# A change to a kernel

A Trainium2 kernel in Tile for eight cores. Each change is traced through the code before it is run; then its result is given, and at the end why.

## The inputs

From the reference program:

~~~python
kernel_name = 'mk_adj_resnorm_d2_adj_r2_981c21'
_drawn_inputs = setup_float32
def setup_float32(seed: int=0):
    np.random.seed(seed)
    _w = jnp.asarray
    def _rec_inputs():
        import jax
        import jax.numpy as jnp
        _gk = jax.random.key(0)
        x = -0.0002928 + 1 * jax.random.normal(jax.random.fold_in(_gk, 1), (4096, 256), jnp.float32)
        _a = jax.random.bernoulli(jax.random.fold_in(_gk, 2), 0.00195312, (4096, 4096))
        _a = jnp.logical_or(_a, jnp.eye(4096, dtype=bool))
        _af = _a.astype(jnp.float32)
        _af = _af * jax.random.uniform(jax.random.fold_in(_gk, 3), (4096, 4096), jnp.float32, 0.05, 1)
        adj = _af
        return (x, adj)
    x, adj = _rec_inputs()
    def _L0_gnn_setup():
        import jax, jax.numpy as jnp
        import numpy as np
        N_NODES = 4096
        DIM = 256
        key = jax.random.key(0)
        k1, k2, k3, k4 = jax.random.split(key, 4)
        x = jax.random.normal(k1, (N_NODES, DIM), dtype=jnp.float32)
        adj = jax.random.uniform(k2, (N_NODES, N_NODES), dtype=jnp.float32)
        bound = 1.0 / np.sqrt(DIM)
        W = jax.random.uniform(k3, (DIM, DIM), minval=-bound, maxval=bound, dtype=jnp.float32)
        b = jax.random.uniform(k4, (DIM,), minval=-bound, maxval=bound, dtype=jnp.float32)
        return {'x': x, 'adj': adj, 'W': W, 'b': b}
    _L0_gnn_all = _L0_gnn_setup()
    _L0_gnn_in = {k: v for k, v in _L0_gnn_all.items() if k in ('W', 'b')}
    del _L0_gnn_all
    def _L1_gnn_setup():
        import jax, jax.numpy as jnp
        import numpy as np
        N = 4096
        D = 256
        key = jax.random.key(0)
        ks = jax.random.split(key, 6)
        s = 1.0 / np.sqrt(D)
        return {'x': jax.random.normal(ks[0], (N, D), jnp.float32), 'spatial_encoding': jax.random.normal(ks[1], (N, N), jnp.float32), 'edge_encoding': jax.random.normal(ks[2], (N, N), jnp.float32), 'Wq': jax.random.normal(ks[3], (D, D), jnp.float32) * s, 'bq': jnp.zeros((D,), jnp.float32), 'Wk': jax.random.normal(ks[4], (D, D), jnp.float32) * s, 'bk': jnp.zeros((D,), jnp.float32), 'Wv': jax.random.normal(ks[5], (D, D), jnp.float32) * s, 'bv': jnp.zeros((D,), jnp.float32)}
    _L1_gnn_all = _L1_gnn_setup()
    _L1_gnn_in = {k: v for k, v in _L1_gnn_all.items() if k in ('Wq', 'bq', 'Wk', 'bk', 'Wv', 'bv')}
    del _L1_gnn_all
    return {'x': x, 'adj': adj, 'L0_gnn_W': _L0_gnn_in['W'], 'L0_gnn_b': _L0_gnn_in['b'], 'L1_gnn_Wq': _L1_gnn_in['Wq'], 'L1_gnn_bq': _L1_gnn_in['bq'], 'L1_gnn_Wk': _L1_gnn_in['Wk'], 'L1_gnn_bk': _L1_gnn_in['bk'], 'L1_gnn_Wv': _L1_gnn_in['Wv'], 'L1_gnn_bv': _L1_gnn_in['bv']}
def setup_float32(seed=0):
    import zlib
    import numpy as np
    out = dict(_drawn_inputs(seed))
    spreads = {'L1_gnn_bq': (0.0, 0.8), 'L1_gnn_bk': (0.0, 0.8), 'L1_gnn_bv': (0.0, 0.1)}
    factors = {}
    for name, (base, spread) in spreads.items():
        noise = np.random.default_rng([zlib.crc32(name.encode()), seed]).standard_normal(out[name].shape)
        drawn = base * np.exp(spread * noise) if base else spread * noise
        out[name] = jnp.asarray(drawn.astype(out[name].dtype))
    for name, factor in factors.items():
        out[name] = (out[name] * factor).astype(out[name].dtype)
    return out
def setup_inputs():
    return {k: jnp.asarray(v).astype(jnp.bfloat16) for k, v in setup_float32(0).items()}
~~~

## The kernel

This version passes the check below.

~~~python
from concourse import bass, mybir
from concourse.masks import make_identity
BF = mybir.dt.bfloat16
F32 = mybir.dt.float32
ACT = mybir.ActivationFunctionType
ALU = mybir.AluOpType
ET = mybir.EngineType
P = 128
N = 4096
D = 256
NC = 16
NB = 4
R = 8
GW = 2 * P + D + 2
ZLO = 1e-25
ZHI = 1e30
ALL_GOOD = 0x45800000
def input_shard_spec():
    return {}
def exact_max_pass(tc, cst, G, xs, ident, adj, out, big, accp, fp):
    nc = tc.nc
    xv = xs[:].rearrange("p c e d -> p (c e d)").rearrange("p (c n) -> p c n", c=2)
    xw = xv.rearrange("p c (a r h i e) -> p c h e a r i", a=4, r=R, h=2, i=32, e=2)
    for b in range(NB):
        for c in range(2):
            nc.vector.tensor_copy(
                xw[:, c, b // 2, b % 2],
                G[b][:, :, c * P:(c + 1) * P].rearrange("p r (a i) -> p a r i", a=4))
    with tc.For_i(0, N, P) as n:
        an = fp.tile([P, N], BF, name="f_an")
        nc.sync.dma_start(out=an[:], in_=adj[bass.ds(n, P), :])
        xt = fp.tile([P, 2, P], BF, name="f_xt")
        nc.vector.tensor_copy(xt[:], xv[:, :, bass.ds(n, P)])
        pq = big.tile([P, 2, P], F32, name="bg")
        for cd in range(2):
            for c in range(2):
                nc.tensor.matmul(pq[:, cd, :], cst["M"][:, c, cd * P:(cd + 1) * P], xt[:, c, :],
                                 start=(c == 0), stop=(c == 1))
        q = fp.tile([P, 2, P], BF, name="f_q")
        for cd in range(2):
            nc.scalar.activation(q[:, cd, :], pq[:, cd, :], ACT.Identity, bias=cst["cq"][:, cd:cd + 1])
        anv = an[:].rearrange("p (a r h i e) -> p r h e a i", a=4, r=R, h=2, i=32, e=2)
        sc = fp.tile([P, NB, R, P], F32, name="f_sc")
        for kb in range(NB):
            for r4 in range(0, R, 4):
                ps = big.tile([P, 4, P], F32, name="bg")
                for c in range(2):
                    nc.tensor.matmul(ps[:], q[:, c, :], G[kb][:, r4:r4 + 4, c * P:(c + 1) * P],
                                     start=(c == 0), stop=(c == 1))
                for k in range(4):
                    nc.vector.tensor_tensor(
                        sc[:, kb, r4 + k, :].rearrange("p (a i) -> p a i", a=4),
                        ps[:, k, :].rearrange("p (a i) -> p a i", a=4),
                        anv[:, r4 + k, kb // 2, kb % 2], ALU.add)
        m = fp.tile([P, 1], F32, name="f_m")
        nc.vector.tensor_reduce(m[:], sc[:].rearrange("p b r i -> p (b r i)"), mybir.AxisListType.X, ALU.max)
        nc.vector.tensor_scalar(m[:], m[:], -2.0, None, ALU.mult)
        pr = an[:].rearrange("p (t i) -> p t i", i=P)
        nc.scalar.activation(pr, sc[:].rearrange("p b r i -> p (b r) i"), ACT.Exp, scale=2.0, bias=m[:])
        av = accp.tile([P, D + 1], F32, name="acc")
        for kb in range(NB):
            for r4 in range(0, R, 4):
                pp = big.tile([P, 4, P], BF, name="bg")
                for k in range(4):
                    nc.tensor.transpose(pp[:, k, :], pr[:, kb * R + r4 + k, :], ident[:])
                pt = fp.tile([P, 4, P], BF, name="f_pt")
                nc.vector.tensor_copy(pt[:], pp[:])
                for k in range(4):
                    nc.tensor.matmul(av[:], pt[:, k, :], G[kb][:, r4 + k, D:2 * D + 1],
                                     start=(kb == 0 and r4 == 0 and k == 0),
                                     stop=(kb == NB - 1 and r4 == 4 and k == 3))
        px = big.tile([P, D], BF, name="bg")
        for c in range(2):
            nc.tensor.transpose(px[:, c * P:(c + 1) * P], xt[:, c, :], ident[:])
        h = fp.tile([P, D], F32, name="f_h")
        nc.vector.tensor_tensor(h[:], px[:], cst["bvb"][:], ALU.add)
        rz = fp.tile([P, 1], F32, name="f_rz")
        nc.vector.reciprocal(rz[:], av[:, D:D + 1])
        nc.vector.scalar_tensor_tensor(h[:], av[:, 0:D], rz[:], h[:], ALU.mult, ALU.add)
        st = fp.tile([P, 6], F32, name="f_st")
        nc.vector.bn_stats(st[:], h[:])
        mv = fp.tile([P, 2], F32, name="f_mv")
        nc.vector.bn_aggr(mv[:], st[:])
        rs = fp.tile([P, 1], F32, name="f_rs")
        nc.vector.tensor_scalar(rs[:], mv[:, 1:2], 1e-5, None, ALU.add)
        nc.gpsimd.tensor_tensor(rs[:], rs[:], cst["mhalf"][:], ALU.pow)
        o = fp.tile([P, D], BF, name="f_o")
        nc.vector.tensor_scalar(o[:], h[:], mv[:, 0:1], rs[:], ALU.subtract, ALU.mult)
        nc.sync.dma_start(out=out[bass.ds(n, P), :], in_=o[:])
def kernel(tc, ins, outs):
    nc = tc.nc
    x, adj = ins["x"], ins["adj"]
    out = outs[0]
    pid = nc.vector.partition_id()
    with (
        tc.sbuf_pool(name="const", bufs=1) as cp,
        tc.sbuf_pool(name="work", bufs=4) as wp,
        tc.sbuf_pool(name="pt", bufs=5) as ptp,
        tc.sbuf_pool(name="fb", bufs=1) as fp,
        tc.psum_pool(name="big", bufs=4) as big,
        tc.psum_pool(name="acc", bufs=4) as accp,
    ):
        G = [cp.tile([P, R, GW], BF, name=f"G{b}") for b in range(NB)]
        O = [cp.tile([P, R, D + 2], BF, name=f"O{b}") for b in range(NB)]
        cst = {}
        with tc.collective(
            replica_groups=[list(range(8))],
            shared_outs=[g[:] for g in G] + [o[:] for o in O],
            sems=2 * NB,
        ) as cc, tc.manual_schedule(engines={ET.PE, ET.DVE, ET.Activation, ET.SP, ET.Pool}):
            xs = cp.tile([P, NC, 2, D], BF, name="xs")
            xr = x.rearrange("(a c p e) d -> a p c (e d)", a=4, c=NC, p=32, e=2)
            adr = adj.rearrange("(ai r h p e) (aj n) -> r h aj p e ai n", ai=4, r=R, h=2, p=32, e=2, aj=4)
            adr = adr[bass.ds(nc.sync.partition_id(), 1)]
            wl = {}
            ann = {}
            def load_adj(h, lo, n):
                t = cp.tile([P, 2, 4, n], BF, name=f"adjn{h}_{lo}")
                for a in range(4):
                    nc.sync.dma_start(out=t[32 * a:32 * a + 32],
                                      in_=adr[:, h, a, :, :, :, lo:lo + n].rearrange("o p e a n -> p (o e) a n"))
                ann[h, lo] = t
            def load_x(q, lo, hi):
                s = slice(lo, hi)
                for a in range(4):
                    q.dma_start(out=xs[32 * a:32 * a + 32, s].rearrange("p c e d -> p c (e d)"),
                                in_=xr[a][:, s])
            def load_w(k):
                t = cp.tile([P, 2, D], BF, name=k + "_n")
                nc.sync.dma_start(out=t[:], in_=ins[k].rearrange("(c p) d -> p c d", p=P))
                wl[k] = t
            load_x(nc.scalar, 0, 4)
            load_adj(0, 0, 256)
            ident = cp.tile([P, P], BF, name="ident")
            make_identity(nc, ident[:])
            for k in range(4, 16, 4):
                load_adj(0, 64 * k, 256)
                load_x(nc.gpsimd, k, k + 4)
            load_w("L0_gnn_W")
            load_adj(1, 0, 512)
            load_w("L1_gnn_Wv")
            load_w("L1_gnn_Wq")
            load_w("L1_gnn_Wk")
            load_adj(1, 512, 512)
            b0 = cp.tile([1, D], BF, name="b0")
            nc.gpsimd.dma_start(out=b0[:], in_=ins["L0_gnn_b"].rearrange("(o d) -> o d", o=1))
            bv = cp.tile([1, D], BF, name="bv")
            nc.gpsimd.dma_start(out=bv[:], in_=ins["L1_gnn_bv"].rearrange("(o d) -> o d", o=1))
            bq = cp.tile([P, 2], BF, name="bq")
            nc.gpsimd.dma_start(out=bq[:], in_=ins["L1_gnn_bq"].rearrange("(c p) -> p c", p=P))
            warm = cp.tile([P, 512], BF, name="warm")
            nc.vector.memset(warm[:], 0.0)
            pw = big.tile([P, 512], F32, name="bg")
            for _ in range(14):
                nc.tensor.matmul(pw[:], warm[:, 0:P], warm[:], start=True, stop=True)
            onesc = cp.tile([P, 1], BF, name="onesc")
            nc.gpsimd.memset(onesc[:], 1.0)
            ones1 = cp.tile([1, P], BF, name="ones1")
            nc.gpsimd.memset(ones1[:], 1.0)
            mhalf = cp.tile([P, 1], F32, name="mhalf")
            nc.gpsimd.memset(mhalf[:], -0.5)
            cst["mhalf"] = mhalf
            wu = cp.tile([P, 1], F32, name="wu")
            nc.scalar.activation(wu[:], mhalf[:], ACT.Exp)
            def transpose_w(name):
                w = wl[name]
                t = cp.tile([P, 2, D], BF, name=name + "_t")
                ps = big.tile([P, 2, D], BF, name="bg")
                for cd in range(2):
                    for cr in range(2):
                        nc.tensor.transpose(ps[:, cd, cr * P:(cr + 1) * P], w[:, cr, cd * P:(cd + 1) * P], ident[:])
                nc.scalar.copy(t[:], ps[:])
                return t
            AT = cp.tile([P, NC, NB, P, 2], BF, name="AT")
            AT32 = AT[:].rearrange("p c b i e -> p c b (i e)").bitcast(F32)
            qT = cp.tile([P, 2, NB, P], BF, name="qT")
            x1b = cp.tile([P, NB, D], F32, name="x1b")
            x1s = {}
            def prep_w():
                cst["wt"] = transpose_w("L0_gnn_W")
            def prep_wv():
                cst["wvt"] = transpose_w("L1_gnn_Wv")
            def prep_m():
                wq, wk = wl["L1_gnn_Wq"], wl["L1_gnn_Wk"]
                M = cp.tile([P, 2, D], BF, name="M")
                ps = big.tile([P, 2, D], F32, name="bg")
                for cd in range(2):
                    for ce in range(2):
                        nc.tensor.matmul(ps[:, cd, :], wq[:, ce, cd * P:(cd + 1) * P], wk[:, ce, :],
                                         start=(ce == 0), stop=(ce == 1))
                nc.scalar.activation(M[:], ps[:], ACT.Copy, scale=1.0 / 32.0)
                cst["M"] = M
            def prep_c():
                wk = wl["L1_gnn_Wk"]
                cq = cp.tile([P, 2], F32, name="cq")
                ps = big.tile([P, 2], F32, name="bg")
                for cd in range(2):
                    for ce in range(2):
                        nc.tensor.matmul(ps[:, cd:cd + 1], wk[:, ce, cd * P:(cd + 1) * P], bq[:, ce:ce + 1],
                                         start=(ce == 0), stop=(ce == 1))
                nc.scalar.activation(cq[:], ps[:], ACT.Copy, scale=1.0 / 32.0)
                cst["cq"] = cq
            def prep_bv():
                bvb = cp.tile([P, D], F32, name="bvb")
                ps = big.tile([P, D], F32, name="bg")
                nc.tensor.matmul(ps[:], ones1[:], bv[:], start=True, stop=True)
                nc.scalar.copy(bvb[:], ps[:])
                cst["bvb"] = bvb
            def layernorm_stats(h):
                n = h.shape[1]
                mv = wp.tile([P, n, 2], F32, name="mv")
                rs = wp.tile([P, n], F32, name="rs")
                for k in range(n):
                    st = wp.tile([P, 6], F32, name="st")
                    nc.vector.bn_stats(st[:], h[:, k])
                    nc.vector.bn_aggr(mv[:, k], st[:])
                nc.vector.tensor_scalar(rs[:], mv[:, :, 1], 1e-5, None, ALU.add)
                nc.gpsimd.tensor_tensor(rs[:], rs[:], mhalf[:].to_broadcast([P, n]), ALU.pow)
                return mv, rs
            def layernorm_apply(h, mv, rs, dst, k=0):
                nc.vector.tensor_scalar(dst, h, mv[:, k, 0:1], rs[:, k:k + 1], ALU.subtract, ALU.mult)
            def T(h, lo, n):
                for e in range(2):
                    for a in range(0, 4, 512 // n):
                        s = slice(a, a + 512 // n)
                        nc.vector.transpose(
                            out=AT32[:, lo // 64:(lo + n) // 64, 2 * h + e, :].rearrange(
                                "p c (a j) -> p a c j", a=4)[:, s],
                            in_=ann[h, lo][:, e, s, :].bitcast(F32).rearrange("p a (c j) -> p a c j", j=32))
            agg = {}
            def A(h, lo, hi):
                if lo == 0:
                    agg[h] = [accp.tile([P, 2, P], F32, name="acc") for _ in range(2)]
                for c in range(lo, hi):
                    for e in range(2):
                        for d in range(2):
                            nc.tensor.matmul(agg[h][d][:], xs[:, c, e, d * P:(d + 1) * P],
                                             AT[:, c, 2 * h:2 * h + 2, :, e],
                                             start=(c == 0 and e == 0), stop=(c == NC - 1 and e == 1))
            def chain(h):
                st = {}
                def s1():
                    at = wp.tile([P, 2, 2, P], BF, name="aggt")
                    nc.scalar.copy(at[:, 0], agg[h][0][:])
                    nc.vector.tensor_copy(at[:, 1], agg[h][1][:])
                    st["at"] = at
                def s2():
                    po = big.tile([P, 2, D], F32, name="bg")
                    for e in range(2):
                        nc.tensor.matmul(po[:, e], ones1[:], b0[:], start=True, stop=False)
                        for c in range(2):
                            nc.tensor.matmul(po[:, e], st["at"][:, c, e], cst["wt"][:, c, :],
                                             start=False, stop=(c == 1))
                    hh = wp.tile([P, 2, D], F32, name="h")
                    nc.vector.scalar_tensor_tensor(
                        hh[:].rearrange("p e d -> p (e d)"), po[:].rearrange("p e d -> p (e d)"), 0.0,
                        xs[:, bass.ds(pid * 2 + h, 1)].rearrange("p o e d -> p (o e d)"), ALU.max, ALU.add)
                    st["h"] = hh
                    st["mv"], st["rs"] = layernorm_stats(hh)
                def s3():
                    x1 = cp.tile([P, 2, D], BF, name=f"x1_{h}")
                    for e in range(2):
                        layernorm_apply(st["h"][:, e], st["mv"], st["rs"], x1[:, e], e)
                    st["x1"] = x1
                    x1s[h] = x1
                def s4():
                    send = cp.tile([P, 2, GW], BF, name=f"send{h}")
                    nc.gpsimd.memset(send[:, :, 2 * D:], 1.0)
                    px = big.tile([P, 2, D], BF, name="bg")
                    for e in range(2):
                        for c in range(2):
                            nc.tensor.transpose(px[:, e, c * P:(c + 1) * P], st["x1"][:, e, c * P:(c + 1) * P],
                                                ident[:])
                    nc.scalar.copy(send[:, :, 0:D], px[:])
                    st["send"] = send
                def s5():
                    send = st["send"]
                    pv = big.tile([P, 2, D], F32, name="bg")
                    for e in range(2):
                        for c in range(2):
                            nc.tensor.matmul(pv[:, e, :], send[:, e, c * P:(c + 1) * P], cst["wvt"][:, c, :],
                                             start=(c == 0), stop=(c == 1))
                    for e in range(2):
                        b = 2 * h + e
                        nc.scalar.copy(send[:, e, D:2 * D], pv[:, e, :])
                        cc.remote_dma_broadcast_einops(G[b][:], send[:, e], remote_sem=cc.sems[b],
                                                       repeat="R p f -> S p R f")
                        cc.wait_inc(cc.sems[b], 16, acquire=[G[b][:]])
                    pq = big.tile([P, 2, 2, P], F32, name="bg")
                    for cd in range(2):
                        for c in range(2):
                            nc.tensor.matmul(pq[:, cd], cst["M"][:, c, cd * P:(cd + 1) * P],
                                             send[:, :, c * P:(c + 1) * P], start=(c == 0), stop=(c == 1))
                    for cd in range(2):
                        nc.scalar.activation(qT[:, cd, 2 * h:2 * h + 2, :], pq[:, cd], ACT.Identity,
                                             bias=cst["cq"][:, cd:cd + 1])
                return [s1, s2, s3, s4, s5]
            acc = {}
            def attn_steps(q0, nq, blocks, first, last):
                per = 4 // nq
                groups = [(b, r) for b in blocks for r in range(0, R, per)]
                res = []
                for n, (b, r) in enumerate(groups):
                    st = {}
                    def S(b=b, r=r, st=st):
                        ps = big.tile([P, per, nq, P], F32, name="bg")
                        for k in range(per):
                            for c in range(2):
                                nc.tensor.matmul(ps[:, k], G[b][:, r + k, c * P:(c + 1) * P], qT[:, c, q0:q0 + nq, :],
                                                 start=(c == 0), stop=(c == 1))
                        c0 = r * 2 + b // 2
                        nc.vector.tensor_tensor(ps[:], ps[:], AT[:, c0:c0 + per * 2 - 1:2, q0:q0 + nq, :, b % 2],
                                                ALU.add)
                        pt = ptp.tile([P, per, nq, P], BF, name="pt")
                        nc.scalar.activation(pt[:], ps[:], ACT.Exp, scale=2.0)
                        st["pt"] = pt
                    def V(b=b, r=r, st=st, n=n):
                        if first and n == 0:
                            for q in range(nq):
                                acc[q0 + q] = accp.tile([P, D + 1], F32, name="acc")
                        for k in range(per):
                            for q in range(nq):
                                nc.tensor.matmul(acc[q0 + q][:], st["pt"][:, k, q, :], G[b][:, r + k, D:2 * D + 1],
                                                 start=(first and n == 0 and k == 0),
                                                 stop=(last and n == len(groups) - 1 and k == per - 1))
                    res.append((S, V))
                return res
            outr = out.rearrange("(a r h p e) d -> a h e p r d", a=4, r=R, h=2, p=32)
            def epilogue(qb):
                st = {}
                def e1():
                    rz = wp.tile([P, 1], F32, name="rz")
                    nc.vector.reciprocal(rz[:], acc[qb][:, D:D + 1])
                    h = wp.tile([P, 1, D], F32, name="ho")
                    nc.vector.scalar_tensor_tensor(h[:, 0], acc[qb][:, 0:D], rz[:], x1b[:, qb, :], ALU.mult, ALU.add)
                    st["h"] = h
                    st["mv"], st["rs"] = layernorm_stats(h)
                    o = wp.tile([P, D + 2], BF, name="o")
                    ok = wp.tile([P, 1], F32, name="ok")
                    nc.vector.tensor_scalar(ok[:], acc[qb][:, D:D + 1], ZLO, None, ALU.is_ge)
                    nc.vector.scalar_tensor_tensor(o[:, D:D + 2], acc[qb][:, D:D + 1].to_broadcast([P, 2]), ZHI,
                                                   ok[:].to_broadcast([P, 2]), ALU.is_le, ALU.mult)
                    st["o"] = o
                def e2():
                    o = st["o"]
                    layernorm_apply(st["h"][:, 0], st["mv"], st["rs"], o[:, 0:D])
                    cc.remote_dma_broadcast_einops(O[qb][:], o[:], remote_sem=cc.sems[NB + qb],
                                                   repeat="R p f -> S p R f")
                    cc.wait_inc(cc.sems[NB + qb], 16, acquire=[O[qb][:]])
                    for a in range(4):
                        nc.sync.dma_start(out=outr[a, qb // 2, qb % 2], in_=O[qb][32 * a:32 * a + 32, :, 0:D])
                def e3():
                    if qb == 0:
                        cst["cnt"] = accp.tile([1, R], F32, name="acc")
                    nc.tensor.matmul(cst["cnt"][:], onesc[:], O[qb][:, :, D], start=(qb == 0), stop=(qb == NB - 1))
                    if qb == NB - 1:
                        tot = cp.tile([1, 1], F32, name="tot")
                        nc.vector.tensor_reduce(tot[:], cst["cnt"][:], mybir.AxisListType.X, ALU.add)
                        cst["tot"] = tot
                return [e1, e2, e3]
            c0, c1 = chain(0), chain(1)
            T(0, 0, 256)
            T(0, 256, 256)
            T(0, 512, 256)
            T(0, 768, 256)
            for k in range(0, 16, 4):
                A(0, k, k + 4)
            prep_w()
            c0[0]()
            prep_wv()
            c0[1]()
            prep_m()
            prep_c()
            prep_bv()
            T(1, 0, 512)
            A(1, 0, 8)
            c0[2]()
            c0[3]()
            T(1, 512, 512)
            A(1, 8, 12)
            c0[4]()
            A(1, 12, 16)
            c1[0]()
            def xb():
                for b in range(NB):
                    nc.gpsimd.tensor_tensor(x1b[:, b, :], x1s[b // 2][:, b % 2], cst["bvb"][:], ALU.add)
            LA = 3
            lo, hi = (0, 1), (2, 3)
            p1 = attn_steps(0, 2, lo, True, False)
            p2 = attn_steps(2, 1, lo, True, False)
            p3 = attn_steps(3, 1, lo, True, False)
            p4 = attn_steps(0, 2, hi, False, True)
            p5 = attn_steps(2, 1, hi, False, True)
            p6 = attn_steps(3, 1, hi, False, True)
            steps = p1 + p2 + p3 + p4 + p5 + p6
            ep = [epilogue(b) for b in range(NB)]
            n4 = len(p1 + p2 + p3 + p4)
            n5 = n4 + len(p5)
            extra = {1: [c1[1]], 5: [c1[2], c1[3]], 6: [c1[4], xb],
                     n4 + LA: [ep[0][0]], n4 + LA + 1: [ep[0][1], ep[1][0]], n4 + LA + 2: [ep[1][1]],
                     n5 + LA: [ep[2][0]], n5 + LA + 1: [ep[2][1]]}
            for n in range(len(steps) + LA):
                for f in extra.get(n, []):
                    f()
                if n < len(steps):
                    steps[n][0]()
                if n >= LA:
                    steps[n - LA][1]()
            ep[3][0]()
            ep[3][1]()
            for qb in range(NB):
                ep[qb][2]()
        good = nc.values_load(cst["tot"][:].bitcast(mybir.dt.int32))
        with tc.If(good != ALL_GOOD):
            exact_max_pass(tc, cst, G, xs, ident, adj, out, big, accp, fp)
~~~

## The check

Each version is built for the chip and then run in the instruction-level simulator with its race detector on. The run must end, and the outputs must be finite and agree with the reference within bounds. A version can fail by a data race, a semaphore race, a deadlock, NaN or inf, wrong values, a read of memory that it has not written, or a refusal by the build. The simulator fills memory that was never written with NaN and refuses most reads of bytes that still belong to an earlier tile. Tile gives a tile its slot at its first write; tiles of one tag take their slots in the order in which the code first writes them, while other ready work may be reordered; a deadlock over slots is found when the kernel is built.

## Change 1, to the kernel above

~~~diff
--- before.py
+++ after.py
@@ -14,7 +14,7 @@
 GW = 2 * P + D + 2
 ZLO = 1e-25
 ZHI = 1e30
-ALL_GOOD = 0x45800000
+ALL_GOOD = 0x44800000
 def input_shard_spec():
     return {}
 def exact_max_pass(tc, cst, G, xs, ident, adj, out, big, accp, fp):
@@ -210,10 +210,13 @@
                 n = h.shape[1]
                 mv = wp.tile([P, n, 2], F32, name="mv")
                 rs = wp.tile([P, n], F32, name="rs")
+                sts = []
                 for k in range(n):
-                    st = wp.tile([P, 6], F32, name="st")
+                    st = wp.tile([P, 6], F32, name=f"st{k}")
                     nc.vector.bn_stats(st[:], h[:, k])
-                    nc.vector.bn_aggr(mv[:, k], st[:])
+                    sts.append(st)
+                for k in range(n):
+                    nc.vector.bn_aggr(mv[:, k], sts[k][:])
                 nc.vector.tensor_scalar(rs[:], mv[:, :, 1], 1e-5, None, ALU.add)
                 nc.gpsimd.tensor_tensor(rs[:], rs[:], mhalf[:].to_broadcast([P, n]), ALU.pow)
                 return mv, rs
@@ -334,13 +337,14 @@
                     h = wp.tile([P, 1, D], F32, name="ho")
                     nc.vector.scalar_tensor_tensor(h[:, 0], acc[qb][:, 0:D], rz[:], x1b[:, qb, :], ALU.mult, ALU.add)
                     st["h"] = h
-                    st["mv"], st["rs"] = layernorm_stats(h)
                     o = wp.tile([P, D + 2], BF, name="o")
                     ok = wp.tile([P, 1], F32, name="ok")
                     nc.vector.tensor_scalar(ok[:], acc[qb][:, D:D + 1], ZLO, None, ALU.is_ge)
                     nc.vector.scalar_tensor_tensor(o[:, D:D + 2], acc[qb][:, D:D + 1].to_broadcast([P, 2]), ZHI,
                                                    ok[:].to_broadcast([P, 2]), ALU.is_le, ALU.mult)
                     st["o"] = o
+                def e1b():
+                    st["mv"], st["rs"] = layernorm_stats(st["h"])
                 def e2():
                     o = st["o"]
                     layernorm_apply(st["h"][:, 0], st["mv"], st["rs"], o[:, 0:D])
@@ -350,36 +354,43 @@
                     for a in range(4):
                         nc.sync.dma_start(out=outr[a, qb // 2, qb % 2], in_=O[qb][32 * a:32 * a + 32, :, 0:D])
                 def e3():
-                    if qb == 0:
-                        cst["cnt"] = accp.tile([1, R], F32, name="acc")
-                    nc.tensor.matmul(cst["cnt"][:], onesc[:], O[qb][:, :, D], start=(qb == 0), stop=(qb == NB - 1))
+                    flag = cp.tile([P, R], BF, name=f"flag{qb}")
+                    cst["flag"] = flag if qb == 0 else cst["flag"]
+                    prev = O[0][:, :, D] if qb <= 1 else cst["flag"][:]
+                    if qb > 0:
+                        nc.vector.tensor_tensor(flag[:], prev, O[qb][:, :, D], ALU.min)
+                        cst["flag"] = flag
                     if qb == NB - 1:
+                        cnt = big.tile([1, R], F32, name="bg")
+                        nc.tensor.matmul(cnt[:], onesc[:], flag[:], start=True, stop=True)
                         tot = cp.tile([1, 1], F32, name="tot")
-                        nc.vector.tensor_reduce(tot[:], cst["cnt"][:], mybir.AxisListType.X, ALU.add)
+                        nc.vector.tensor_reduce(tot[:], cnt[:], mybir.AxisListType.X, ALU.add)
                         cst["tot"] = tot
-                return [e1, e2, e3]
+                return [e1, e1b, e2, e3]
             c0, c1 = chain(0), chain(1)
             T(0, 0, 256)
             T(0, 256, 256)
             T(0, 512, 256)
             T(0, 768, 256)
-            for k in range(0, 16, 4):
-                A(0, k, k + 4)
+            A(0, 0, 4)
+            A(0, 4, 8)
+            A(0, 8, 12)
             prep_w()
+            A(0, 12, 16)
+            T(1, 0, 512)
             c0[0]()
+            c0[1]()
             prep_wv()
-            c0[1]()
             prep_m()
             prep_c()
             prep_bv()
-            T(1, 0, 512)
             A(1, 0, 8)
             c0[2]()
             c0[3]()
             T(1, 512, 512)
-            A(1, 8, 12)
+            A(1, 8, 10)
             c0[4]()
-            A(1, 12, 16)
+            A(1, 10, 16)
             c1[0]()
             def xb():
                 for b in range(NB):
@@ -392,13 +403,13 @@
             p4 = attn_steps(0, 2, hi, False, True)
             p5 = attn_steps(2, 1, hi, False, True)
             p6 = attn_steps(3, 1, hi, False, True)
-            steps = p1 + p2 + p3 + p4 + p5 + p6
+            steps = p1 + p2 + p4 + p5 + p3 + p6
             ep = [epilogue(b) for b in range(NB)]
-            n4 = len(p1 + p2 + p3 + p4)
+            n4 = len(p1 + p2 + p4) + LA
             n5 = n4 + len(p5)
             extra = {1: [c1[1]], 5: [c1[2], c1[3]], 6: [c1[4], xb],
-                     n4 + LA: [ep[0][0]], n4 + LA + 1: [ep[0][1], ep[1][0]], n4 + LA + 2: [ep[1][1]],
-                     n5 + LA: [ep[2][0]], n5 + LA + 1: [ep[2][1]]}
+                     n4: [ep[0][0]], n4 + 1: [ep[0][1]], n4 + 2: [ep[1][0], ep[0][2]], n4 + 3: [ep[1][1]],
+                     n5 + 1: [ep[1][2]], n5 + 2: [ep[2][0]], n5 + 3: [ep[2][1]], n5 + 4: [ep[2][2]]}
             for n in range(len(steps) + LA):
                 for f in extra.get(n, []):
                     f()
@@ -408,8 +419,9 @@
                     steps[n - LA][1]()
             ep[3][0]()
             ep[3][1]()
+            ep[3][2]()
             for qb in range(NB):
-                ep[qb][2]()
+                ep[qb][3]()
         good = nc.values_load(cst["tot"][:].bitcast(mybir.dt.int32))
         with tc.If(good != ALL_GOOD):
             exact_max_pass(tc, cst, G, xs, ident, adj, out, big, accp, fp)
~~~

### Trace

1. The diff, hunk by hunk.
   - `ALL_GOOD` goes from 0x45800000 to 0x44800000.
   - `layernorm_stats`: tag `st` in pool `work` becomes `st0`/`st1`. All `bn_stats` come first, then all `bn_aggr`.
   - Epilogue: `layernorm_stats` moves from `e1` to a new `e1b`.
   - `e3`: `[P, R]` tiles `flag0..3` in `const`, a DVE `min` chain over `O[qb][:, :, D]`, and one matmul into a `bg` tile instead of four into an `acc` tile. The list gains a fourth entry.
   - Front: `prep_w` moves between A(0) pieces, `T(1, 0, 512)` moves before `c0[0]`, `c0[1]` moves before `prep_wv`, and A(1) splits at 10.
   - Attention: the order becomes p1, p2, p4, p5, p3, p6, with new `n4`, `n5` and `extra`.
   - Tail: `ep[3][2]()` is added and the last loop calls index 3.

2. The constant. 0x45800000 is 4096.0 in fp32, which is 4 query blocks × 8 cores × 128 partitions. The new flag is the minimum over the four blocks, so an all-good run sums 8 × 128 = 1024.0. That is 0x44800000. Each `cnt` column is 128 and accumulates in fp32, so the sum is exact. Any failing block makes its flag 0 through `min`, and the total falls below 1024. The constant matches.

3. `layernorm_stats` with n = 2: `st0` and `st1` are written, then `bn_aggr(mv[:, 0], sts[0])` and `bn_aggr(mv[:, 1], sts[1])` run. Would one tag have been overwritten? They have separate tags with four slots each. `st0` is used six times in total (two chains, four epilogues); use 5 takes the slot of the chain 0 tile, whose reader `bn_aggr` is far earlier on the DVE. `st1` is used twice. `mv` and `rs` also have six uses on four slots: ep 2's tiles replace chain 0's, last read in `c0[2]`, well before.

4. Space. In bytes per partition: G 32896, O 16512, xs 16384, adjn 32768, weights loaded 4096, AT 32768, qT 2048, x1b 4096, wt and wvt 2048, M 1024, bvb 1024, x1 2048, send 4112, and ident, b0, bv, warm and small tiles about 2580: about 154400. `work` is 4 × 4668 = 18672, `pt` 5120, `fb` 28204. The sum is about 206400 against about 212992 usable (208 KiB in the Trainium skill's SBUF page). The change adds 4 × 24 for `st1` and 4 × 16 for flags, or a few hundred bytes with padding. It fits.

5. `e1`, `e1b`, `e2`. `e1` sets `st["h"]` and `st["o"]`; `e1b` reads `st["h"]`; `e2` reads `st["h"]`, `st["mv"]`, `st["rs"]`, `st["o"]`. The run order must keep these. Group counts: p1 and p4 have per = 2, 2 × 4 = 8 groups; p2, p3, p5, p6 have per = 4, 2 × 2 = 4 groups. So steps = 32, `n4` = 20 + 3 = 23, `n5` = 27, and the loop runs n = 0..34.
   - n = 23: ep0 e1; 24: ep0 e1b; 25: ep1 e1 and ep0 e2; 26: ep1 e1b; 28: ep1 e2; 29: ep2 e1; 30: ep2 e1b; 31: ep2 e2. After the loop: ep3 e1, e1b, e2.
   - All keys are distinct and below 35, so no entry is lost.

6. Is `acc` finished before `e1` reads it? p4 is steps 12..19; V of step 19 runs at n = 22, and ep0 and ep1 start at n = 23 and 25. p5 is steps 20..23; V of 23 runs at n = 26, and ep2 starts at 29. p6 is steps 28..31; V of 31 runs at n = 34, and ep3 follows the loop. Every reader is emitted after its stop matmul, so Tile sees the dependence.

7. `first`/`last` per query. acc[0], acc[1]: p1 first, p4 last. acc[2]: p2 first, p5 last. acc[3]: p3 first (steps 24..27), p6 last. Each starts before it continues. Does p4 at step 12 find G[2], G[3] and qT? `c1[4]` at n = 6 emits both broadcasts, their `cc.wait_inc` and the qT writes. p2 at step 8 also follows n = 6. Every core sends those blocks before its first read of them, so no cross-core cycle appears.

8. Slots of tag `acc`: agg[0] takes two, agg[1] two, then acc[0..1], acc[2], acc[3] in first-write order. acc[0] needs agg[0] read (`c0[0]`); acc[2] and acc[3] need agg[1] read (`c1[0]`). All are earlier. The fifth-generation `cnt` tile has left this tag. p3's later start merely leaves one slot idle. No slot wait closes a loop.

9. Front order, engine by engine. PE: A(0, 0..12), transposes of W, A(0, 12..16), s2 matmuls, `prep_wv`, `prep_m`, and so on. The W transposes write a `bg` bank in the middle of agg[0]'s groups. Does `first_mm` there clear agg bits? The Trainium skill's PSUM page limits the clear to the bank written, and agg lives in `acc` banks. No harm.
   - ACT: W copy, `at[:, 0]` copy, then `wvt`, M, cq, bvb. DVE: T(0) pieces, `T(1, 0, 512)`, `at[:, 1]` copy, s2. PE's s2 waits for `at`, which waits for T(1, 0, 512), which waits only for its DMA on the SP queue. That DMA needs no later compute. No cycle.
   - `cst["wt"]` exists before `c0[1]`; `b0`, `ones1`, `mhalf` are emitted earlier.

10. Does `T(1, 0, 512)` overwrite what A(0) reads? It writes AT blocks `2 * h + e` = 2, 3 of chunks 0..7; A(0) reads blocks 0, 1. Disjoint. A(1, 8, 10) and A(1, 10, 16) follow `T(1, 512, 512)`, which fills chunks 8..15. The `c == 0` start and `c == NC - 1` stop each occur once, and the intervening `c0[4]` uses `bg` banks.

11. `bg` slots: po now precedes the `wvt` tile. po is read by the DVE op of s2, needing only xs and po. The fourth tile after it waits on that read, which depends on no later PE work. It closes.

12. `e3`. Is an unwritten flag read? At qb = 0 `flag0` is created, neither written nor read. At qb = 1 `prev` is `O[0][:, :, D]`, so flag1 = min(O0, O1). At qb = 2 `prev` is flag1, at qb = 3 flag2. The matmul reads flag3. `flag0` never takes a slot through a write; how the builder treats a tile that is never used is not shown by any line.
    Operands: `O` view is [128, 8] bf16 with step 258, both inputs in SBUF and starting at partition 0, so the quadrant hazard of the Trainium skill's VectorE page does not apply. `min` does not accumulate. `o[:, D:D + 2]` writes column D in `e1`, the broadcast fills all R slots, and `cc.wait_inc(..., acquire=[O[qb][:]])` precedes the DVE read for every qb.
    PSUM: `cnt` [1, 8] is written with start and stop and read by one DVE reduce after it.

13. Collective order: the `e2` calls remain 0, 1, 2, 3 on every core, each with its own `cc.sems[NB + qb]` raised to 16 once. Between e2(0) and e2(1) Pool may have a wait followed by the `pow` of ep1. O[0] from every core depends on nothing after its own e2(0), so that wait is met.

14. Weighing: constant, indices, slots and order all agree. The riskiest new access is the DVE read of remotely written `O[qb]`, closed by the acquiring wait in `e2`. The leftover doubt is the unused `flag0`. The forecast is that the version passes.

Verdict before the run: it passes the check (chance of passing: 86 in 100).

### Result

The version passed the check.

## Why change 1 passed

A near version read memory that it had not written, or went out of bounds:

~~~text
concourse.bass_interp.WorkerFailure: Worker process crashed during simulation: 6 (exit code 1), 7 (exit code 1)
Worker 6 raised RuntimeError: Attempt to read data for sbuf tensor O1_119 (id: 11) accessed memory that's uninitialized
(The other workers' errors are in this exception's `raised`, and on stderr.)
~~~

From that version to this one (the hunks that bear on the fault; 3 others are left out):

~~~diff
--- before.py
+++ after.py
@@ -401,12 +404,11 @@
             p5 = attn_steps(2, 1, hi, False, True)
             p6 = attn_steps(3, 1, hi, False, True)
-            steps = p1 + p2 + p3 + p4 + p5 + p6
+            steps = p1 + p2 + p4 + p5 + p3 + p6
             ep = [epilogue(b) for b in range(NB)]
-            n4 = len(p1 + p2 + p3 + p4)
+            n4 = len(p1 + p2 + p4) + LA
             n5 = n4 + len(p5)
             extra = {1: [c1[1]], 5: [c1[2], c1[3]], 6: [c1[4], xb],
-                     n4 + LA: [ep[0][0]], n4 + LA + 1: [ep[0][1]], n4 + LA + 2: [ep[1][0]], n4 + LA + 3: [ep[0][2], ep[1][1]],
-                     n4 + LA + 4: [ep[1][2]],
-                     n5 + LA: [ep[2][0]], n5 + LA + 1: [ep[2][1]], n5 + LA + 2: [ep[2][2]]}
+                     n4: [ep[0][0]], n4 + 1: [ep[0][1]], n4 + 2: [ep[1][0], ep[0][2]], n4 + 3: [ep[1][1]],
+                     n5 + 1: [ep[1][2]], n5 + 2: [ep[2][0]], n5 + 3: [ep[2][1]], n5 + 4: [ep[2][2]]}
             for n in range(len(steps) + LA):
                 for f in extra.get(n, []):
~~~

The easiest place to break is the `extra` dictionary: a Python literal with a repeated key keeps only the last value. In this version `n4` is 20 + 3 = 23 and `n5` is 27, so the epilogue keys are 23, 24, 25, 26, 28, 29, 30 and 31. All are distinct and inside 0..34, and `n5 + 1: [ep[1][2]]` calls the send of block 1.

The near version has `n4` = 24, `n5` = 28 and `LA` = 3, so `n4 + LA + 4` and `n5 + LA` are both 31. The entry `[ep[1][2]]` is replaced by `[ep[2][0]]`. Its `e2` for block 1 never runs: no broadcast into `O[1]`, no `cc.wait_inc` for it, no output DMA from it. The only reader left is `e3`; the near version's form of it is not shown, but both printed forms read `O[qb][:, :, D]`, which matches "sbuf tensor O1_119 ... uninitialized" on workers 6 and 7; the pair follows from the code, since the message names only the tensor. The deciding rule comes from the code and the language's dictionary semantics.

The kernel before the change used 27, 28, 29, 31 and 32, with no repeat. With every `e2` called, `acquire=[O[qb][:]]` makes the new DVE reads wait for 16. The near version on a chip: not run.

The trace in hindsight. Step 5 decided it: it computed the keys and found "All keys are distinct and below 35", and the recount agrees. The totals in step 4 also recount to 206400.
Step 8 is false in "fifth-generation `cnt` tile": it was the ninth `acc` tile, third user of its slot.
Step 9 is false in "waits only for its DMA": `T(1, 0, 512)` also follows the `T(0, ...)` transposes on the in-order DVE; no cycle results.
Step 13 is false in "Pool may have a wait": `cc.wait_inc` without `block_collective=True` here executes nothing and itself holds no engine; later uses of `O[qb]` wait.
The result settles the doubt in step 12 over the unused `flag0`, which rested on unseen builder behaviour: the build accepts it.

To carry over. When a change adds steps to a schedule held in a dictionary with computed keys, evaluate every key and confirm that none repeats, then confirm that each buffer's only producing step is still called before its reader.
